# A change to a kernel

A Trainium2 kernel in raw Bass. Each change is traced through the code before it is run; then its result is given, and at the end why.

## The inputs

From the reference program:

~~~python
kernel_name = 'mk_rec_standalone_d1_rec_r8_22a765'
~~~

The reference program's inputs, by name, type and shape:

~~~text
r_numeric_feats: float32 [1024, 13]
r_user_input: int32 [1024]
r_item_input: int32 [1024]
r_categorical_feats: int32 [1024, 26]
L0_rec_user_emb: float32 [12500, 64]
L0_rec_item_emb: float32 [12500, 64]
L0_rec_cat_tables: float32 [26, 1250, 64]
L0_rec_num_W: float32 [13, 64]
L0_rec_num_b: float32 [13, 64]
L0_rec_Wc: float32 [4, 2624, 2624]
L0_rec_bc: float32 [4, 2624]
L0_rec_W0: float32 [2624, 1024]
L0_rec_b0: float32 [1024]
L0_rec_Wh: float32 [3, 1024, 1024]
L0_rec_bh: float32 [3, 1024]
L0_rec_Wf: float32 [3648, 1]
L0_rec_bf: float32 [1]
~~~

## The kernel

This version passes the check below. Parts that the changes do not touch are left out, as marked.

~~~python
import concourse.bass as bass
from concourse import mybir
from contextlib import ExitStack
P = 128
BATCH, HALVES = 1024, 2
HB = BATCH // HALVES
EMB, N_NUM, N_CAT, VOCAB, N_ROWS = 64, 13, 26, 1250, 12500
D = (2 + N_NUM + N_CAT) * EMB
MLP = 1024
NT = 21
GW = 3 * P
TAIL = 20
CAT_TILES = list(range(12)) + [18]
# ... lines 14 to 19 stand in the diff
NF = N_CAT + 2
NUMW = N_NUM * EMB
# ... lines 22 to 76 stand in the diff
    f32, f32r, i32 = mybir.dt.float32, mybir.dt.float32r, mybir.dt.int32
    ALU, ACT, AX = mybir.AluOpType, mybir.ActivationFunctionType, mybir.AxisListType
    with ExitStack() as ctx:
        def sb(name, shape, dt=f32):
            return ctx.enter_context(nc.sbuf_tensor(name, shape, dt))
        def sem(name):
            return ctx.enter_context(nc.semaphore(name))
        X = sb("X", [P, 3, NT, HB])
        F = sb("F", [P, HALVES, HB])
        x_hi, x_lo = sb("x_hi", [P, 3, HB], f32r), sb("x_lo", [P, 3, HB], f32r)
# ... lines 87 to 96 stand in the diff
        fold_T = sb("fold_T", [32, 7, P])
# ... lines 98 to 104 stand in the diff
        u_at = NT * HB - 6 * NUMW
        u_c = late[:, u_at:u_at + 2 * NUMW].rearrange("p (t c) -> p t c", t=2)
        u_raw = late[:, u_at + 2 * NUMW:u_at + 4 * NUMW].rearrange("p (t c) -> p t c", t=2)
        u_prod = late[:, u_at + 4 * NUMW:u_at + 6 * NUMW].rearrange("p (t c) -> p t c", t=2)
        early = X[:, 1, :, :].rearrange("p t b -> p (t b)")
# ... lines 110 to 112 left out
        ps = ctx.enter_context(nc.psum_tensor("ps", [P, 8, HB], f32))
        s_const = sem("s_const")
        s_idx = sem("s_idx")
        s_idx_ok = sem("s_idx_ok")
        s_rows = [sem(f"s_rows{i}") for i in range(2)]
        s_a_mm = sem("s_a_mm")
# ... lines 119 to 126 stand in the diff
        s_hi = sem("s_hi")
# ... lines 128 to 133 stand in the diff
        s_dve = sem("s_dve")
# ... lines 135 to 142 stand in the diff
            if ph.looped:
                with eng.Fori(0, 3) as r:
                    body(2 * r + 1, (ph.group0 + 1) % 2)
                    body(2 * r + 2, ph.group0 % 2)
            else:
                for g in range(1, len(ph.widths)):
                    body(g, (ph.group0 + g) % 2)
        def static(g):
            return isinstance(g, int)
        def width(ph, g):
            return group_width(ph, g) if static(g) else GW
        def out_tiles(ph, g):
            return ph.widths[g] // P if static(g) else 3
# ... lines 156 to 201 stand in the diff
        def _(sp):
            sp.dma_start(idx[:], idx_in).then_inc(s_idx, 16)
            sp.dma_start(idx_c, idx_cst).then_inc(s_idx, 16)
            sp.dma_start(F[:], feats).then_inc(s_const, 16)
            sp.dma_start(fold_w, fold).then_inc(s_const, 16)
            sp.dma_start(fold_T[:], fold_t).then_inc(s_const, 16)
            sp.dma_start(col[:], cols).then_inc(s_const, 16)
# ... lines 209 to 225 stand in the diff
                        src = stream[bass.ds(at + q * (3 * P * w), P * n * w)]
# ... lines 227 to 258 stand in the diff
                                table, j = (user, item)[f], N_CAT + f
                            else:
# ... lines 261 to 306 stand in the diff
                        s3 = 3 * ph.steps * g + 3 * q + 3 * ph.step0
# ... lines 308 to 321 stand in the diff
                            if t == "F":
                                src = F[:, ph.half, :]
# ... lines 324 to 336 stand in the diff
                                     bias=bf[0:1, 0:1]).then_inc(s_res, 1)
        @block.vector
        def _(dve):
            chain = [0]
            def link(ins):
                chain[0] += 1
# ... lines 343 to 345 left out
            nc.vector.sem_inc(s_out_tile, OUT0)
# ... lines 347 to 349 left out
            link(nc.vector.tensor_tensor(idx_f[:, 2], idx_f[:, 0], idx_f[:, 1], ALU.add))
            link(nc.vector.scalar_tensor_tensor(idx_f[:, 0], idx_f[:, 2], 0.0, idx_c[:, 1], ALU.max, ALU.min))
            nc.vector.tensor_tensor(idx_ok[:], idx_f[:, 0], idx_c[:, 2], ALU.add).then_inc(s_idx_ok, 1)
            dve.wait_ge(s_const, 16 * N_CONST)
            num, wf, bc = (sml[:, k * EMB:(k + 1) * EMB] for k in range(3))
# ... lines 355 to 377 stand in the diff
                    nc.vector.tensor_scalar(tile(ph.dst[0], ph.dst[1] + t), z, bias(ph, t), 0.0, ALU.add, ALU.max
                                            ).then_inc(s_part, 1)
                elif ph.kind == "logit" and g == 4 and m == 2:
                    nc.vector.scalar_tensor_tensor(tmp[0:UW, m % 2], z[0:UW, :], beta[:, 0:1], F[0:UW, ph.half, :],
                                                   ALU.add, ALU.mult).then_inc(s_part, 1)
                else:
                    k = in_order(ph, t) if ph.kind == "logit" else t
                    nc.vector.scalar_tensor_tensor(tmp[:, m % 2], z, bias(ph, k), tile(ph.x0, k),
# ... lines 386 to 394 stand in the diff
                    return
                dve.wait_ge(s_out_tile, t + (ph.tile0 + OUT0))
                if ph.kind == "relu_logit":
                    nc.vector.scalar_tensor_tensor(acc[:], tile(ph.dst[0], ph.dst[1] + t), wf_h(t), acc[:],
                                                   ALU.mult, ALU.add).then_inc(s_out_tile, 1)
                elif g == 4 and m == 2:
                    nc.vector.tensor_tensor(acc[0:UW, :], tmp[0:UW, m % 2], acc[0:UW, :], ALU.add
                                            ).then_inc(s_out_tile, 1)
                else:
                    nc.vector.scalar_tensor_tensor(acc[:], tmp[:, m % 2], wf_x(in_order(ph, t)), acc[:],
                                                   ALU.mult, ALU.add).then_inc(s_out_tile, 1)
            def wf_h(t):
                return col[:, 4 * NT + 32 + t:4 * NT + 33 + t]
            def wf_x(t):
                return col[:, 4 * NT + 40 + t:4 * NT + 41 + t]
# ... lines 410 to 420 stand in the diff
                        link(nc.vector.memset(acc[:], 0.0))
                    def step(q, b, first):
                        s3 = 3 * ph.steps * g + 3 * q + 3 * ph.step0
# ... lines 424 to 435 stand in the diff
                                src = F[rows, ph.half, :]
# ... lines 437 to 462 stand in the diff
                    pe.wait_ge(s_a, c - 1)
                for i in range(7):
# ... lines 465 to 500 stand in the diff
                        if ph.half == 1 and ph.name == "L0" and static(g) and g == 0 and static(q) and q == 3:
                            logit(0)
                        tiles = ph.c_tiles if b == "C" else [0, 1, 2]
# ... lines 504 to 520 stand in the diff
    import numpy as np
    import concourse.bacc as bacc
    from concourse.bass_utils import run_bass_kernel_spmd as run
    v = {k.replace("L0_rec_", "").replace("r_", "", 1) if k.startswith("r_") else k.replace("L0_rec_", ""):
# ... lines 525 to 532 left out
    rows = feature_rows()
    allr = np.concatenate(rows)
    Wc, W0, Wh = v["Wc"], v["W0"], v["Wh"]
# ... lines 536 to 538 left out
    def put(ph, tiles):
        at = 0
        for g in range(len(ph.widths)):
            w = group_width(ph, g)
            cut = [t[:, at:at + w] for t in tiles]
            at += w
# ... lines 545 to 551 stand in the diff
            put(ph, reorder(W0, rows[:12] + rows[18:20], np.arange(MLP)))
        elif ph.name[0] == "H":
            put(ph, [Wh[int(ph.name[1])][P * k:P * (k + 1)] for k in range(8)])
        elif ph.name == "L3":
# ... lines 556 to 558 left out
    stream = np.concatenate(parts)
    assert stream.size == STREAM, (stream.size, STREAM)
    num = np.zeros((7 * P, A_COLS), f4)
    n0 = 2 * EMB
    num[:NUMW, :7 * GW] = Wc[0][n0:n0 + NUMW][:, allr]
    num[:NUMW, 7 * GW:] = W0[n0:n0 + NUMW]
    num_rows = np.ascontiguousarray(num.reshape(7, P, A_CHUNKS, A_CW).transpose(2, 1, 0, 3))
    num_ej = n0 + np.arange(NUMW).reshape(N_NUM, EMB).T.reshape(-1)
    u_rows = np.ascontiguousarray(Wc[3][allr][:, num_ej].reshape(NT, P, NUMW))
    idx = np.concatenate([v["categorical_feats"], v["user_input"][:, None], v["item_input"][:, None]], axis=1)
    idx = np.ascontiguousarray(idx.reshape(8, P, NF).transpose(1, 0, 2).reshape(P, 8 * NF))
    size = np.array([VOCAB] * N_CAT + [N_ROWS] * 2, f4)
    base = np.array([VOCAB * j for j in range(N_CAT)] + [0, 0], f4)
    idx_cst = np.ascontiguousarray(np.broadcast_to(np.stack([np.tile(x, 8) for x in (size, size - 1, base)]),
                                                   (P, 3, 8 * NF)))
    fold = np.zeros((P, 7, P), f4)
# ... lines 575 to 583 left out
    feats = np.zeros((P, BATCH), f4)
    for c in (0, 64):
        feats[c:c + N_NUM] = v["numeric_feats"].T
        feats[c + N_NUM:c + N_FOLD] = 1.0
    feats = feats.reshape(P, HALVES, HB)
    wf = v["Wf"][:, 0]
    u_cst = np.ascontiguousarray(np.broadcast_to(
        np.stack([v["num_W"].T.reshape(-1), v["num_b"].T.reshape(-1), wf[num_ej]]), (P, 3, NUMW)))
    cols = np.zeros((P, 8 * NT), f4)
    for i in range(4):
        cols[:, i * NT:(i + 1) * NT] = v["bc"][i][allr].reshape(NT, P).T
    cols[:, 4 * NT:4 * NT + 8] = v["b0"].reshape(8, P).T
    for i in range(3):
        cols[:, 4 * NT + 8 * (i + 1):4 * NT + 8 * (i + 2)] = v["bh"][i].reshape(8, P).T
    cols[:, 4 * NT + 32:4 * NT + 40] = wf[D:].reshape(8, P).T
# ... lines 599 to 601 left out
    small = np.zeros((P, 3 * EMB + 1 + P + NT * UW), f4)
# ... lines 603 to 623 left out
~~~

## The check

Each version is built for the chip and then run in the instruction-level simulator with its race detector on. The run must end, and the outputs must be finite and agree with the reference within bounds. A version can fail by a data race, a semaphore race, a deadlock, NaN or inf, wrong values, a read of memory that it has not written, or a refusal by the build. The simulator fills memory that was never written with NaN and refuses most reads of bytes that still belong to an earlier tile.

## Change 1, to the kernel above

~~~diff
--- before.py
+++ after.py
@@ -14,6 +14,7 @@
 UI_TILE = 19
 NUM_TILES = [12, 13, 14, 15, 16, 17, TAIL]
 GATHERED = CAT_TILES + [UI_TILE]
+GS = 3
 A_COLS = 7 * GW + MLP
 A_CHUNKS = 16
 A_CW = A_COLS // A_CHUNKS
@@ -22,55 +23,58 @@
 UW = 32
 N_FOLD = 2 * N_NUM + 1
 class Phase:
-    def __init__(self, name, n_ab, c_tiles, widths, looped, kind):
-        self.name, self.n_ab, self.c_tiles, self.widths = name, n_ab, c_tiles, widths
-        self.looped, self.kind = looped, kind
-        self.steps = 2 * n_ab + 1
+    def __init__(self, name, k0, n_ab, c_tiles, widths, looped, kind, paired):
+        self.name, self.k0, self.n_ab, self.c_tiles, self.widths = name, k0, n_ab, c_tiles, widths
+        self.looped, self.kind, self.paired = looped, kind, paired
+        self.steps = 2 * n_ab + (1 if c_tiles else 0)
         self.folded = "F" in c_tiles
-        self.stacked = len(c_tiles) == 3
+        self.dma = {"A": 1, "B": 1, "C": 2 if self.folded else 1}
 def make_plan():
-    full = [GW] * 7
-    mlp = [GW, GW, 2 * P]
+    full, mlp, last = [GW] * 7, [GW, GW, 2 * P], [GW] * 5
+    folded, plain, hidden = [18, 19, "F"], [18, 19, TAIL], [6, 7]
     plan, step, group, tile, part = [], 0, 0, 0, 0
     fills = {"A": 0, "B": 0, "C": 0}
+    stream = 0
     for half in range(HALVES):
         x0, other = (0, 2) if half == 0 else (2, 0)
+        first = ([("L0a", 0, 1, [], full, False, "partial", 0, x0, 1),
+                  ("L0b", 6, 1, folded, full, True, "rest", 0, x0, 1)] if half == 0 else
+                 [("L0", 0, 2, folded, full, True, "first", EMB, x0, 1)])
         off = 0
-        for name, n_ab, c, widths, looped, kind, src, dst in (
-                ("L0", 2, [18, 19, "F"], full, True, "cross", x0, 1),
-                ("M0", 2, [18, 19, "F"], mlp, False, "relu", x0, (other, 0)),
-                ("H0", 1, [6, 7], mlp, False, "relu", (other, 0), (other, 8)),
-                ("H1", 1, [6, 7], mlp, False, "relu", (other, 8), (other, 0)),
-                ("H2", 1, [6, 7], mlp, False, "relu_logit", (other, 0), (other, 8)),
-                ("L1", 3, [18, 19, 20], full, True, "cross", 1, other),
-                ("L2", 3, [18, 19, 20], full, True, "cross", other, 1),
-                ("L3", 3, [18, 19, 20], [GW] * 5, False, "logit", 1, None)):
-            ph = Phase(name, n_ab, c, widths, looped, kind)
+        for *args, src, dst in first + [
+                ("M0", 0, 2, folded, mlp, False, "relu", 0, x0, (other, 0)),
+                ("H0", 0, 1, hidden, mlp, False, "relu", 0, (other, 0), (other, 8)),
+                ("H1", 0, 1, hidden, mlp, False, "relu", 0, (other, 8), (other, 0)),
+                ("H2", 0, 1, hidden, mlp, False, "relu_logit", 0, (other, 0), (other, 8)),
+                ("L1", 0, 3, plain, full, True, "cross", EMB, 1, other),
+                ("L2", 0, 3, plain, full, True, "cross", EMB, other, 1),
+                ("L3", 0, 3, plain, last, False, "logit", UW, 1, None)]:
+            ph = Phase(*args)
             ph.half, ph.x0 = half, x0
             ph.src = src if isinstance(src, tuple) else (src, 0)
             ph.dst = dst if isinstance(dst, tuple) else (dst, 0)
-            ph.step0, ph.group0, ph.tile0, ph.off = step, group, tile, off
+            ph.index, ph.step0, ph.group0, ph.tile0, ph.part0 = len(plan), step, group, tile, part
             ph.fills0 = dict(fills)
-            ph.index = len(plan)
-            ph.part0 = part
-            part += 0 if kind == "relu" else sum(widths) // P
-            ph.dma = {"A": 1, "B": 1, "C": 2 if ph.folded else 1}
+            if ph.name == "L0b":
+                ph.off, ph.sizes = 6 * P * GW, plan[-1].sizes
+            else:
+                ph.off = off
+                tiles = 14 if ph.name == "L0a" else 6 * ph.n_ab + (2 if ph.folded else len(ph.c_tiles))
+                ph.sizes = [P * tiles * group_width(ph, g) for g in range(len(ph.widths))]
+                off += sum(ph.sizes)
             plan.append(ph)
-            step += ph.steps * len(widths)
-            group += len(widths)
-            tile += sum(widths) // P
-            for b, n in (("A", n_ab), ("B", n_ab), ("C", 1)):
-                fills[b] += n * ph.dma[b] * len(widths)
-            if kind == "logit":
-                for b, n in (("A", n_ab), ("B", n_ab), ("C", 1)):
-                    fills[b] += n
-            for g in range(len(widths)):
-                off += group_size(ph, g)
-    return plan, off
+            n = len(ph.widths)
+            step += ph.steps * n
+            group += n
+            if ph.kind != "partial":
+                tile += sum(ph.widths) // P
+                part += 0 if ph.kind in ("relu", "first") else sum(ph.widths) // P
+            for b, k in (("A", ph.n_ab), ("B", ph.n_ab), ("C", 1 if ph.c_tiles else 0)):
+                fills[b] += k * (ph.dma[b] * n + (1 if ph.kind == "logit" else 0))
+        stream = off
+    return plan, stream
 def group_width(ph, g):
     return 2 * P if (ph.kind == "logit" and g == 4) else ph.widths[g]
-def group_size(ph, g):
-    return P * (6 * ph.n_ab + (2 if ph.folded else len(ph.c_tiles))) * group_width(ph, g)
 PLAN, STREAM = make_plan()
 def build(nc, stream, num_rows, u_rows, cat, user, item, idx_in, idx_cst, fold, fold_t, feats, u_cst,
           cols, small, out):
@@ -87,10 +91,11 @@
         w_hi, w_lo = sb("w_hi", [P, 3, GW], f32r), sb("w_lo", [P, 3, GW], f32r)
         raw = {b: sb("raw" + b, [P, 3, GW]) for b in "ABC"}
         A = sb("A", [P, A_COLS])
-        U = sb("U", [P, NT, UW])
-        G = sb("G", [P, 2, 4, P])
+        U = sb("U", [P, NT, 2 * UW])
+        G = sb("G", [P, GS, 4, P])
         acc = sb("acc", [P, HB])
         tmp = sb("tmp", [P, 2, HB])
+        swap = sb("swap", [P, HB])
         idx, idx_ok = sb("idx", [P, 8 * NF], i32), sb("idx_ok", [P, 8 * NF], i32)
         col = sb("col", [P, 8 * NT])
         sml = sb("sml", [UW, 3 * EMB])
@@ -98,7 +103,7 @@
         ident = sb("ident", [P, P])
         ones = col[:, 8 * NT - 1:8 * NT]
         beta = sb("beta", [UW, 1])
-        res = sb("res", [1, BATCH])
+        res = tmp[0:1, :, :].rearrange("p a b -> p (a b)")
         bf = sb("bf", [1, 1])
         late = X[:, 2, :, :].rearrange("p t b -> p (t b)")
         rows_buf = [late[:, i * 7 * A_CW:(i + 1) * 7 * A_CW].rearrange("p (t c) -> p t c", t=7) for i in range(2)]
@@ -119,8 +124,9 @@
         s_a = sem("s_a")
         s_uc = sem("s_uc")
         s_ur = [sem(f"s_ur{i}") for i in range(2)]
+        s_b1 = sem("s_b1")
         s_u = sem("s_u")
-        s_gather = [sem(f"s_gather{i}") for i in range(2)]
+        s_gather = [sem(f"s_gather{i}") for i in range(GS)]
         s_tp = sem("s_tp")
         s_x0 = sem("s_x0")
         s_raw = {b: sem("s_raw" + b) for b in "ABC"}
@@ -128,6 +134,9 @@
         s_lo = sem("s_lo")
         s_pe = sem("s_pe")
         s_out_tile = sem("s_out_tile")
+        s_early = sem("s_early")
+        s_swap = sem("s_swap")
+        s_sum = sem("s_sum")
         s_logit = sem("s_logit")
         s_res = sem("s_res")
         s_part = sem("s_part")
@@ -135,8 +144,9 @@
         s_stored = sem("s_stored")
         block = ctx.enter_context(nc.Block())
         N_CONST = 8
-        U_OPS = 7
-        U_DONE = 2 + U_OPS * NT
+        U_EARLY = 12
+        U_DONE = 2 + 2 * NT + 1
+        EARLY = 6
         LO0, PE0, OUT0 = 6, 3, 1
         def groups(eng, ph, body):
             body(0, ph.group0 % 2)
@@ -156,46 +166,59 @@
         def raw_count(ph, g, q, b):
             per = ph.dma[b]
             n = ph.n_ab if b != "C" else 1
-            nth = pair["i"] if b != "C" else 0
+            nth = turn["i"] if b != "C" else 0
             if ph.kind == "logit" and static(g) and g == 4:
                 return 16 * (ph.fills0[b] + 4 * n * per + 2 * (nth + 1))
             return 16 * per * n * g + 16 * per * nth + 16 * (ph.fills0[b] + per)
-        pair = {}
+        turn = {}
         def ab_loop(eng, ph, body, straight=False):
-            pair["i"] = 0
+            turn["i"] = 0
             body(0, "A", True)
             body(1, "B", False)
             if ph.n_ab > 2 and not straight:
                 with eng.Fori(1, ph.n_ab) as i:
-                    pair["i"] = i
+                    turn["i"] = i
                     body(2 * i, "A", False)
                     body(2 * i + 1, "B", False)
             else:
                 for i in range(1, ph.n_ab):
-                    pair["i"] = i
+                    turn["i"] = i
                     body(2 * i, "A", False)
                     body(2 * i + 1, "B", False)
         prep_at = {}
-        order = NUM_TILES + GATHERED
-        prep_at[(0, "L0", 0, 0)] = NUM_TILES + GATHERED[0:3]
-        for q in range(1, 5):
-            prep_at[(0, "L0", 0, q)] = GATHERED[3 * q:3 * q + 3]
-        later = list(GATHERED + NUM_TILES)
-        for g in range(1, 5):
-            for q in range(7):
-                if later:
-                    prep_at[(0, "L3", g, q)] = [later.pop(0)]
-        prep_list = []
+        a_preps = {2: 0, 5: 1, 8: 2, 11: 3, 14: 4, 15: 5}
+        for (g, q), i in {(1, 0): 6, (2, 0): 7, (2, 1): 8, (3, 0): 9, (4, 0): 10, (4, 1): 11, (5, 1): 12,
+                          (6, 0): 13}.items():
+            prep_at[(0, "L0a", g, q)] = [GATHERED[i]]
+        for i, t in enumerate(GATHERED):
+            prep_at[(0, "L3", 1 + 2 * i // 7, 2 * i % 7)] = [t]
+        for i, t in enumerate(NUM_TILES):
+            prep_at[(0, "L3", 1 + (4 * i + 1) // 7, (4 * i + 1) % 7)] = [t]
+        prep_at = dict(sorted(prep_at.items(), key=lambda kv: (kv[0][1] == "L3", kv[0])))
+        prep_list = [(0, t) for t in NUM_TILES + GATHERED[0:EARLY]]
         for key, tiles in prep_at.items():
             for t in tiles:
-                prep_list.append((0 if key[1] == "L0" else 1, t))
+                prep_list.append((0 if key[1] == "L0a" else 1, t))
         prep_no = {ht: n for n, ht in enumerate(prep_list)}
         gather_list = [ht for ht in prep_list if ht[1] in GATHERED]
         gather_no = {ht: n for n, ht in enumerate(gather_list)}
         def preps(ph, g, q):
             if not (static(g) and static(q)):
                 return []
-            return [(0 if ph.name == "L0" else 1, t) for t in prep_at.get((ph.half, ph.name, g, q), [])]
+            return [(0 if ph.name == "L0a" else 1, t) for t in prep_at.get((ph.half, ph.name, g, q), [])]
+        def prep_in(ph, g):
+            return static(g) and any(k[0:3] == (ph.half, ph.name, g) for k in prep_at)
+        def pair_width(ph, g):
+            return ph.paired if static(g) and g == len(ph.widths) - 1 else 0
+        def before_last(ph, g):
+            for _ in range(2):
+                g -= 1
+                if g < 0:
+                    if ph.index == 0:
+                        return None
+                    ph = PLAN[ph.index - 1]
+                    g = len(ph.widths) - 1
+            return ph, g
         def prepared(ph, tiles):
             return max(prep_no[(ph.half, t)] for t in tiles) + 1
         @block.sync
@@ -209,17 +232,28 @@
             sp.dma_start(sml[:], small[0:UW, 0:3 * EMB]).then_inc(s_const, 16)
             sp.dma_start(bf[:], small[0:1, 3 * EMB:3 * EMB + 1]).then_inc(s_const, 16)
             sp.dma_start(ident[:], small[:, 3 * EMB + 1:3 * EMB + 1 + P]).then_inc(s_const, 16)
-            sp.dma_start(U[:], small[:, 3 * EMB + 1 + P:3 * EMB + 1 + P + NT * UW].rearrange("p (t c) -> p t c", t=NT)).then_inc(s_const, 16)
+            sp.dma_start(U[:, :, 0:UW], small[:, 3 * EMB + 1 + P:3 * EMB + 1 + P + NT * UW].rearrange("p (t c) -> p t c", t=NT)).then_inc(s_const, 16)
+            sp.dma_start(u_c, u_cst[:, 0:2]).then_inc(s_uc, 16)
+            sp.dma_start(u_prod[:, 0], u_cst[:, 2]).then_inc(s_uc, 16)
+            def load_u(t):
+                if t >= 2:
+                    sp.wait_ge(s_u, 2 * (t - 2) + 3)
+                sp.dma_start(u_raw[:, t % 2], u_rows[t]).then_inc(s_ur[t % 2], 16)
             for c in range(A_CHUNKS):
                 if c >= 2:
                     sp.wait_ge(s_a_mm, c - 1)
                 sp.dma_start(rows_buf[c % 2], num_rows[c]).then_inc(s_rows[c % 2], 16)
+                if c < U_EARLY:
+                    load_u(c)
             for ph in PLAN:
                 def sp_group(g, parity, ph=ph):
                     w = width(ph, g)
-                    at = ph.off + (sum(group_size(ph, k) for k in range(g)) if static(g) else 0)
-                    if not static(g):
-                        at = group_size(ph, 0) * g + at
+                    at = ph.off + sum(ph.sizes[:g]) if static(g) else ph.sizes[0] * g + ph.off
+                    if ph.name == "L0a" and g >= 1:
+                        load_u(U_EARLY - 1 + g)
+                    if ph.name == "L0b" and static(g) and g == 0:
+                        for t in range(U_EARLY + 6, NT):
+                            load_u(t)
                     def fill(q, b, first):
                         sp.wait_ge(s_lo, 3 * ph.steps * g + 3 * q + (3 * ph.step0 + 3))
                         n = 2 if b == "C" and ph.folded else (len(ph.c_tiles) if b == "C" else 3)
@@ -227,32 +261,31 @@
                         sp.dma_start(raw[b][:, 0:n, 0:w], src.rearrange("(p t c) -> p t c", p=P, t=n)
                                      ).then_inc(s_raw[b], 16)
                         if b == "C" and ph.folded:
-                            if ph.index == 0 and static(g) and g == 0:
+                            if ph.name == "L0b" and static(g) and g == 0:
                                 sp.wait_ge(s_a, A_CHUNKS)
-                            a0 = 0 if ph.name == "L0" else 7 * GW
+                            a0 = 7 * GW if ph.name == "M0" else 0
                             sp.dma_start(raw[b][:, 2, 0:w], A[:, bass.ds(GW * g + a0, w)]).then_inc(s_raw[b], 16)
                         if ph.kind == "logit" and g == 4:
                             if ph.half == 0 and static(q) and q == 0:
                                 sp.wait_ge(s_u, U_DONE)
-                            sp.dma_start(raw[b][:, :, w:w + UW], U[:, bass.ds(3 * q, 3), :]).then_inc(s_raw[b], 16)
+                            sp.dma_start(raw[b][:, :, w:w + 2 * UW], U[:, bass.ds(3 * q, 3), :]).then_inc(s_raw[b], 16)
                     ab_loop(sp, ph, fill, straight=ph.kind == "logit")
-                    fill(2 * ph.n_ab, "C", False)
+                    if ph.c_tiles:
+                        fill(2 * ph.n_ab, "C", False)
                 groups(sp, ph, sp_group)
             sp.wait_ge(s_res, HALVES)
-            sp.dma_start(out, res[:]).then_inc(s_stored, 16)
+            sp.dma_start(out, res).then_inc(s_stored, 16)
             sp.wait_ge(s_stored, 16)
         @block.gpsimd
         def _(pool):
-            nc.gpsimd.dma_start(u_c, u_cst[:, 0:2]).then_inc(s_uc, 16)
-            nc.gpsimd.dma_start(u_prod[:, 0], u_cst[:, 2]).then_inc(s_uc, 16)
             pool.wait_ge(s_idx_ok, 1)
             def gather(half):
                 for h, t in gather_list:
                     if h != half:
                         continue
                     n = gather_no[(h, t)]
-                    if n >= 2:
-                        pool.wait_ge(s_tp, prep_no[gather_list[n - 2]] + 1)
+                    if n >= GS:
+                        pool.wait_ge(s_tp, prep_no[gather_list[n - GS]] + 1)
                     for c in range(4):
                         for f in range(2):
                             if t == UI_TILE:
@@ -261,46 +294,49 @@
                                 table, j = cat, 2 * CAT_TILES.index(t) + f
                             at = (4 * h + c) * NF + j
                             nc.gpsimd.indirect_dma_start(
-                                out=G[:, n % 2, c, f * EMB:(f + 1) * EMB], out_offset=None, in_=table,
+                                out=G[:, n % GS, c, f * EMB:(f + 1) * EMB], out_offset=None, in_=table,
                                 in_offset=bass.IndirectOffsetOnAxis(ap=idx_ok[:, at:at + 1], axis=0)
-                            ).then_inc(s_gather[n % 2], 16)
+                            ).then_inc(s_gather[n % GS], 16)
             gather(0)
-            nc.gpsimd.dma_start(u_raw[:, 0], u_rows[0]).then_inc(s_ur[0], 16)
-            pool.wait_ge(s_uc, 32)
-            nc.gpsimd.tensor_tensor(u_c[:, 0], u_c[:, 0], u_prod[:, 0], ALU.mult).then_inc(s_u, 1)
-            nc.gpsimd.tensor_tensor(u_c[:, 1], u_c[:, 1], u_prod[:, 0], ALU.mult).then_inc(s_u, 1)
-            pool.wait_ge(s_u, 2)
-            pool.wait_ge(s_const, 16 * N_CONST)
-            for t in range(NT):
-                pool.wait_ge(s_u, U_OPS * t + 2)
-                if t + 1 < NT:
-                    nc.gpsimd.dma_start(u_raw[:, (t + 1) % 2], u_rows[t + 1]).then_inc(s_ur[(t + 1) % 2], 16)
-                pool.wait_ge(s_ur[t % 2], 16 * (t // 2 + 1))
-                rows = u_raw[:, t % 2].unsqueeze(1).to_broadcast([P, 2, NUMW])
-                nc.gpsimd.tensor_tensor(u_prod, rows, u_c, ALU.mult).then_inc(s_u, 1)
-                half, n = NUMW // 2, 1
-                while half >= N_NUM:
-                    pool.wait_ge(s_u, U_OPS * t + 2 + n)
-                    dst = U[:, t, 0:2 * N_NUM].rearrange("p (a c) -> p a c", a=2) if half == N_NUM else u_prod[:, :, 0:half]
-                    nc.gpsimd.tensor_tensor(dst, u_prod[:, :, 0:half], u_prod[:, :, half:2 * half], ALU.add
-                                            ).then_inc(s_u, 1)
-                    half, n = half // 2, n + 1
             gather(1)
         @block.scalar
         def _(act):
             act.wait_ge(s_const, 16 * N_CONST)
-            nc.scalar.copy(res[0:1, 0:1], bf[:])
+            nc.scalar.copy(swap[0:1, 0:1], bf[:])
             def prep(h, t, ph):
                 n = prep_no[(h, t)]
                 act.wait_ge(s_tp, n + 1)
                 if n == NT:
                     act.wait_ge(s_out_tile, ph.tile0 + OUT0)
                 nc.scalar.copy(X[:, 0 if h == 0 else 2, t, :], ps[:, 6 + n % 2, :]).then_inc(s_x0, 1)
+            for t in NUM_TILES:
+                prep(0, t, PLAN[0])
+            for c in range(A_CHUNKS):
+                act.wait_ge(s_a_mm, c + 1)
+                nc.scalar.copy(A[:, c * A_CW:(c + 1) * A_CW], ps[:, c % 2, 0:A_CW]).then_inc(s_a, 1)
+                if c in a_preps:
+                    prep(0, GATHERED[a_preps[c]], PLAN[0])
+            act.wait_ge(s_b1, 1)
+            def take_early(g, parity):
+                for m in range(3):
+                    t = 3 * g + m
+                    nc.scalar.activation(X[:, 1, t, :], ps[:, 3 * parity + m, :], ACT.Identity,
+                                         bias=col[:, t:t + 1]).then_inc(s_early, 1)
+            swaps = [0]
+            def exchange(ph, parity):
+                z, pw = ps[:, 3 * parity + 2, :], ph.paired
+                act.wait_ge(s_out_tile, ph.tile0 + OUT0)
+                if pw == EMB:
+                    nc.scalar.copy(swap[pw:2 * pw, :], z[0:pw, :])
+                nc.scalar.copy(swap[0:pw, :], z[pw:2 * pw, :]).then_inc(s_swap, 1)
             for ph in PLAN:
                 buf, base = ph.src
-                prev = PLAN[ph.index - 1] if ph.index else None
-                def act_group(g, parity, ph=ph, buf=buf, base=base, prev=prev):
-                    w = width(ph, g)
+                def act_group(g, parity, ph=ph, buf=buf, base=base):
+                    w, pw = width(ph, g), pair_width(ph, g)
+                    if static(g) and g == 0:
+                        before = (PLAN[ph.index - 1], len(PLAN[ph.index - 1].widths) - 1) if ph.index else None
+                    else:
+                        before = (ph, g - 1)
                     def step(q, b, first):
                         for h, t in preps(ph, g, q):
                             prep(h, t, ph)
@@ -308,14 +344,22 @@
                         tiles = ph.c_tiles if b == "C" else [0, 1, 2]
                         act.wait_ge(s_raw[b], raw_count(ph, g, q, b))
                         if static(g) and g == 0:
-                            if ph.name in ("L0", "M0"):
-                                ready = [t for t in ph.c_tiles[0:2]] if b == "C" else [3 * q, 3 * q + 1, 3 * q + 2]
+                            if ph.name in ("L0", "L0a", "L0b", "M0"):
+                                ready = ph.c_tiles[0:2] if b == "C" else [ph.k0 + 3 * q + i for i in range(3)]
                                 act.wait_ge(s_x0, prepared(ph, ready))
                             elif b == "C":
                                 act.wait_ge(s_out_tile, ph.tile0 + OUT0)
                             else:
                                 writer = PLAN[ph.index - (5 if ph.name == "L1" else 1)]
                                 act.wait_ge(s_out_tile, 3 * q + (3 + writer.tile0 + OUT0))
+                        if static(q) and q == 1 and before is not None:
+                            bph, bg = before
+                            if bph.kind == "partial" or pair_width(bph, bg):
+                                act.wait_ge(s_pe, 3 * ph.steps * g + (3 * ph.step0 + PE0))
+                                if bph.kind == "partial":
+                                    take_early(bg, 1 - parity)
+                                else:
+                                    exchange(bph, 1 - parity)
                         for j, t in enumerate(tiles):
                             end = j == len(tiles) - 1
                             act.wait_ge(s_pe, s3 + (j - 2 + PE0))
@@ -324,13 +368,21 @@
                             elif b == "C":
                                 src = X[:, buf, base + t, :]
                             else:
-                                src = X[:, buf, bass.ds(3 * q + (base + t), 1), :].rearrange("p a b -> p (a b)")
+                                src = X[:, buf, bass.ds(3 * q + (base + ph.k0 + t), 1), :].rearrange("p a b -> p (a b)")
                             nc.scalar.copy(x_hi[:, j, :], src).then_inc(s_hi, 1)
-                            ww = w + UW if ph.kind == "logit" and w == 2 * P else w
-                            nc.scalar.copy(w_hi[:, j, 0:ww], raw[b][:, j, 0:ww]).then_inc(s_hi, 1 if not end or j == 2 else 3)
-                    ab_loop(act, ph, step, straight=bool(static(g) and any(k[0] == ph.half and k[1] == ph.name and k[2] == g for k in prep_at)))
-                    step(2 * ph.n_ab, "C", False)
+                            if pw:
+                                ww, pair = 2 * P + pw, slice(2 * P + pw, 2 * P + 2 * pw)
+                                nc.scalar.copy(w_lo[:, j, pair], raw[b][:, j, pair])
+                            else:
+                                ww = w
+                            nc.scalar.copy(w_hi[:, j, 0:ww], raw[b][:, j, 0:ww]).then_inc(s_hi, 3 if end and j == 1 else 1)
+                    ab_loop(act, ph, step, straight=prep_in(ph, g))
+                    if ph.c_tiles:
+                        step(2 * ph.n_ab, "C", False)
                 groups(act, ph, act_group)
+            last = PLAN[-1]
+            act.wait_ge(s_pe, 3 * (last.step0 + last.steps * 5) + PE0)
+            exchange(last, (last.group0 + 4) % 2)
             for h in range(HALVES):
                 act.wait_ge(s_logit, h + 1)
                 nc.scalar.activation(res[0:1, h * HB:(h + 1) * HB], ps[0:1, 7 - h, :], ACT.Sigmoid,
@@ -355,23 +407,47 @@
             link(nc.vector.tensor_tensor(wf, wf, bc, ALU.mult))
             link(nc.vector.tensor_tensor(num, num, wf, ALU.mult))
             link(nc.vector.tensor_reduce(beta[:], num, AX.X, ALU.add))
-            for c in range(A_CHUNKS):
-                dve.wait_ge(s_a_mm, c + 1)
-                nc.vector.tensor_copy(A[:, c * A_CW:(c + 1) * A_CW], ps[:, c % 2, 0:A_CW]).then_inc(s_a, 1)
+            nc.vector.tensor_scalar(col[:, 0:NT], col[:, 0:NT], 1.0, None, ALU.add).then_inc(s_b1, 1)
+            dve.wait_ge(s_uc, 32)
+            nc.vector.tensor_tensor(u_c[:, 0], u_c[:, 0], u_prod[:, 0], ALU.mult).then_inc(s_u, 1)
+            nc.vector.tensor_tensor(u_c[:, 1], u_c[:, 1], u_prod[:, 0], ALU.mult).then_inc(s_u, 1)
+            def make_u(t):
+                dve.wait_ge(s_ur[t % 2], 16 * (t // 2 + 1))
+                dve.wait_ge(s_u, 2 * t + 2)
+                rows = u_raw[:, t % 2].unsqueeze(1).to_broadcast([P, 2, NUMW])
+                nc.vector.tensor_tensor(u_prod, rows, u_c, ALU.mult).then_inc(s_u, 1)
+                dve.wait_ge(s_u, 2 * t + 3)
+                nc.vector.tensor_reduce(U[:, t, 0:2 * N_NUM], u_prod.rearrange("p a (j e) -> p (a j) e", e=EMB),
+                                        AX.X, ALU.add).then_inc(s_u, 1)
+            for t in range(U_EARLY):
+                make_u(t)
             def bias(ph, t):
-                at = {"L0": 0, "L1": NT, "L2": 2 * NT, "L3": 3 * NT, "M0": 4 * NT, "H0": 4 * NT + 8,
+                at = {"L0": 0, "L0b": 0, "L1": NT, "L2": 2 * NT, "L3": 3 * NT, "M0": 4 * NT, "H0": 4 * NT + 8,
                       "H1": 4 * NT + 16, "H2": 4 * NT + 24}[ph.name]
                 return col[:, bass.ds(at + t, 1)]
             def tile(b, k):
                 return X[:, b, bass.ds(k, 1), :].rearrange("p a b -> p (a b)")
             def in_order(ph, k):
                 return k if ph.kind != "logit" or k < 12 else k + 6
+            def halves(ph, parity):
+                n = 2 * EMB if ph.paired == EMB else ph.paired
+                pairs[0] += 1
+                dve.wait_ge(s_swap, pairs[0])
+                nc.vector.tensor_tensor(swap[0:n, :], ps[0:n, 3 * parity + 2, :], swap[0:n, :], ALU.add
+                                        ).then_inc(s_sum, 1)
+            pairs = [0]
             def take(ph, g, m, parity):
                 z = ps[:, 3 * parity + m, :]
+                if m == 2 and pair_width(ph, g):
+                    z = swap[:]
+                    dve.wait_ge(s_sum, pairs[0])
                 t = 3 * g + m
-                if ph.kind == "relu":
-                    if ph.name == "H0" and ph.half == 0 and t == 0:
-                        dve.wait_ge(s_u, U_DONE)
+                if ph.kind == "first":
+                    nc.vector.scalar_tensor_tensor(tile(1, t), z, bias(ph, t), tile(ph.x0, t), ALU.add, ALU.mult
+                                                   ).then_inc(s_out_tile, 1)
+                elif ph.kind == "rest":
+                    nc.vector.tensor_tensor(tmp[:, m % 2], z, tile(1, t), ALU.add).then_inc(s_part, 1)
+                elif ph.kind == "relu":
                     nc.vector.tensor_scalar(tile(ph.dst[0], ph.dst[1] + t), z, bias(ph, t), 0.0, ALU.add, ALU.max
                                             ).then_inc(s_out_tile, 1)
                 elif ph.kind == "relu_logit":
@@ -386,9 +462,13 @@
                                                    ALU.add, ALU.mult).then_inc(s_part, 1)
             def finish(ph, g, m):
                 t = 3 * g + m
-                if ph.kind == "relu":
+                if ph.kind in ("relu", "first"):
                     return
                 dve.wait_ge(s_part, t + (ph.part0 + 1))
+                if ph.kind == "rest":
+                    nc.vector.tensor_tensor(tile(1, t), tmp[:, m % 2], tile(ph.x0, t), ALU.mult
+                                            ).then_inc(s_out_tile, 1)
+                    return
                 if ph.kind == "cross":
                     nc.vector.tensor_tensor(tile(ph.dst[0], t), tmp[:, m % 2], tile(ph.src[0], t), ALU.add
                                             ).then_inc(s_out_tile, 1)
@@ -410,11 +490,18 @@
             for ph in PLAN:
                 buf, base = ph.src
                 def dve_group(g, parity, ph=ph, buf=buf, base=base):
-                    w = width(ph, g)
+                    w, pw = width(ph, g), pair_width(ph, g)
                     if static(g) and g == 0:
                         before = (PLAN[ph.index - 1], len(PLAN[ph.index - 1].widths) - 1) if ph.index else None
                     else:
                         before = (ph, g - 1)
+                    if ph.name == "L0a" and g >= 1:
+                        make_u(U_EARLY - 1 + g)
+                    if ph.name == "L0b" and static(g) and g == 0:
+                        for t in range(U_EARLY + 6, NT):
+                            make_u(t)
+                        dve.wait_ge(s_u, U_DONE - 1)
+                        nc.vector.tensor_copy(U[:, :, UW:2 * UW], U[:, :, 0:UW]).then_inc(s_u, 1)
                     if ph.name == "M0" and static(g) and g == 0:
                         if ph.half:
                             dve.wait_ge(s_logit, ph.half)
@@ -424,12 +511,17 @@
                         tiles = ph.c_tiles if b == "C" else [0, 1, 2]
                         for j, t in enumerate(tiles):
                             dve.wait_ge(s_hi, 6 * ph.steps * g + 6 * q + (6 * ph.step0 + 2 * j + 2))
-                            take_now = static(q) and q == 1 and before is not None and j < out_tiles(*before)
+                            take_now = (static(q) and q == 1 and before is not None and before[0].kind != "partial"
+                                        and j < out_tiles(*before))
                             if take_now:
                                 bph, bg = before
                                 if j == 0:
                                     dve.wait_ge(s_pe, 3 * ph.steps * g + (3 * ph.step0 + PE0))
+                                if ph.name == "L0b" and static(bg) and bg == 0 and j == 0:
+                                    dve.wait_ge(s_early, NT)
                                 take(bph, bg, j, 1 - parity)
+                                if j == 1 and pair_width(bph, bg):
+                                    halves(bph, 1 - parity)
                             stack = j == 2 and b == "C"
                             rows = slice(64, P) if stack else slice(0, P)
                             if t == "F":
@@ -437,26 +529,48 @@
                             elif b == "C":
                                 src = X[rows, buf, base + t, :]
                             else:
-                                src = X[:, buf, bass.ds(3 * q + (base + t), 1), :].rearrange("p a b -> p (a b)")
+                                src = X[:, buf, bass.ds(3 * q + (base + ph.k0 + t), 1), :].rearrange("p a b -> p (a b)")
                             dst = x_hi if stack else x_lo
                             nc.vector.tensor_tensor(dst[rows, j, :], src, x_hi[rows, j, :], ALU.subtract)
-                            ww = w + UW if ph.kind == "logit" and w == 2 * P else w
+                            ww = 2 * P + pw if pw else w
+                            if pw:
+                                nc.vector.tensor_tensor(w_hi[:, j, ww:ww + pw], raw[b][:, j, ww:ww + pw],
+                                                        w_hi[:, j, 2 * P:ww], ALU.subtract)
                             nc.vector.tensor_tensor(w_lo[:, j, 0:ww], raw[b][:, j, 0:ww], w_hi[:, j, 0:ww],
                                                     ALU.subtract).then_inc(s_lo, 1 if not (j == 1 and len(tiles) == 2) else 2)
                             if take_now:
                                 finish(bph, bg, j)
                     ab_loop(dve, ph, step)
-                    step(2 * ph.n_ab, "C", False)
+                    if ph.c_tiles:
+                        step(2 * ph.n_ab, "C", False)
                 groups(dve, ph, dve_group)
             last = PLAN[-1]
             dve.wait_ge(s_pe, 3 * (last.step0 + last.steps * 5) + PE0)
             for m in range(3):
+                if m == 2:
+                    halves(last, (last.group0 + 4) % 2)
                 take(last, 4, m, (last.group0 + 4) % 2)
                 finish(last, 4, m)
         @block.tensor
         def _(pe):
             nc.tensor.sem_inc(s_pe, PE0)
+            def prep(h, t):
+                n = prep_no[(h, t)]
+                if n >= 2:
+                    pe.wait_ge(s_x0, n - 1)
+                bank = ps[:, 6 + n % 2, :]
+                if t in GATHERED:
+                    k = gather_no[(h, t)]
+                    pe.wait_ge(s_gather[k % GS], 128 * (k // GS + 1))
+                    for c in range(4):
+                        mm = nc.tensor.transpose(bank[:, c * P:(c + 1) * P], G[:, k % GS, c, :], ident[:])
+                else:
+                    i = NUM_TILES.index(t)
+                    mm = nc.tensor.matmul(bank, fold_T[:, i, :], F[0:32, h, :], start=True, stop=True)
+                mm.then_inc(s_tp, 1)
             pe.wait_ge(s_const, 16 * N_CONST)
+            for t in NUM_TILES:
+                prep(0, t)
             for c in range(A_CHUNKS):
                 pe.wait_ge(s_rows[c % 2], 16 * (c // 2 + 1))
                 if c >= 2:
@@ -465,36 +579,27 @@
                     mm = nc.tensor.matmul(ps[:, c % 2, 0:A_CW], fold_w[:, i, :], rows_buf[c % 2][:, i, :],
                                           start=(i == 0), stop=(i == 6))
                 mm.then_inc(s_a_mm, 1)
+                if c in a_preps:
+                    prep(0, GATHERED[a_preps[c]])
             pe.wait_ge(s_a, A_CHUNKS)
-            def prep(h, t):
-                n = prep_no[(h, t)]
-                if n >= 2:
-                    pe.wait_ge(s_x0, n - 1)
-                bank = ps[:, 6 + n % 2, :]
-                if t in GATHERED:
-                    k = gather_no[(h, t)]
-                    pe.wait_ge(s_gather[k % 2], 128 * (k // 2 + 1))
-                    for c in range(4):
-                        mm = nc.tensor.transpose(bank[:, c * P:(c + 1) * P], G[:, k % 2, c, :], ident[:])
-                else:
-                    i = NUM_TILES.index(t)
-                    mm = nc.tensor.matmul(bank, fold_T[:, i, :], F[0:32, h, :], start=True, stop=True)
-                mm.then_inc(s_tp, 1)
             def logit(half):
                 if half == 0:
                     pe.wait_ge(s_x0, len(prep_list))
-                done = PLAN[(half + 1) * len(PLAN) // HALVES - 1]
+                done = [ph for ph in PLAN if ph.half == half][-1]
                 pe.wait_ge(s_out_tile, done.tile0 + 15 + OUT0)
                 nc.tensor.matmul(ps[0:1, 7 - half, :], ones, acc[:], start=True, stop=True).then_inc(s_logit, 1)
             for ph in PLAN:
                 def pe_group(g, parity, ph=ph):
                     mt = out_tiles(ph, g)
-                    if not (ph.index == 0 and static(g) and g == 0):
-                        if static(g):
-                            before = (3 * (g - 1) if g else -(PLAN[ph.index - 1].widths[-1] // P))
-                            pe.wait_ge(s_out_tile, ph.tile0 + before + OUT0)
+                    pw = pair_width(ph, g)
+                    if not static(g):
+                        pe.wait_ge(s_out_tile, 3 * g + (ph.tile0 - 3 + OUT0))
+                    elif before_last(ph, g) is not None:
+                        bph, bg = before_last(ph, g)
+                        if bph.kind == "partial":
+                            pe.wait_ge(s_early, 3 * bg + 3)
                         else:
-                            pe.wait_ge(s_out_tile, 3 * g + (ph.tile0 - 3 + OUT0))
+                            pe.wait_ge(s_out_tile, bph.tile0 + 3 * bg + out_tiles(bph, bg) + OUT0)
                     def step(q, b, first):
                         for h, t in preps(ph, g, q):
                             prep(h, t)
@@ -504,17 +609,26 @@
                         for j, t in enumerate(tiles):
                             pe.wait_ge(s_lo, 3 * ph.steps * g + 3 * q + (3 * ph.step0 + j + 1 + LO0))
                             stack = j == 2 and b == "C"
-                            end = b == "C" and j == len(tiles) - 1
+                            last_step = b == "C" or (not ph.c_tiles and q == 2 * ph.n_ab - 1)
+                            end = last_step and j == len(tiles) - 1
+                            if ph.name == "L0b" and static(g) and g == 0 and b == "C" and j == 0:
+                                pe.wait_ge(s_early, NT)
                             for m in range(mt):
                                 bank = ps[:, 3 * parity + m, :]
                                 cs = slice(m * P, (m + 1) * P)
-                                nc.tensor.matmul(bank, w_hi[:, j, cs], x_hi[:, j, :], start=(first and j == 0), stop=False)
-                                mm = nc.tensor.matmul(bank, w_lo[:, j, cs], x_hi[:, j, :], start=False, stop=(end and stack))
+                                paired = m == 2 and pw
+                                mm = nc.tensor.matmul(bank, w_hi[:, j, cs], x_hi[:, j, :], start=(first and j == 0),
+                                                      stop=bool(end and stack and paired))
+                                if not paired:
+                                    mm = nc.tensor.matmul(bank, w_lo[:, j, cs], x_hi[:, j, :], start=False,
+                                                          stop=(end and stack))
                                 if not stack:
-                                    mm = nc.tensor.matmul(bank, w_hi[:, j, cs], x_lo[:, j, :], start=False, stop=end)
+                                    mm = nc.tensor.matmul(bank, (w_lo if paired else w_hi)[:, j, cs], x_lo[:, j, :],
+                                                          start=False, stop=end)
                             mm.then_inc(s_pe, 2 if (end and j == 1) else 1)
-                    ab_loop(pe, ph, step, straight=bool(static(g) and any(k[0] == ph.half and k[1] == ph.name and k[2] == g for k in prep_at)))
-                    step(2 * ph.n_ab, "C", False)
+                    ab_loop(pe, ph, step, straight=prep_in(ph, g))
+                    if ph.c_tiles:
+                        step(2 * ph.n_ab, "C", False)
                 groups(pe, ph, pe_group)
             logit(1)
 def kernel(**inputs):
@@ -545,7 +659,7 @@
             n = len(cut)
             for q in range(0, n, 3):
                 parts.append(np.stack(cut[q:q + 3], axis=1).reshape(-1))
-    for ph in PLAN[:len(PLAN) // 2]:
+    for ph in [ph for ph in PLAN if ph.half == 1]:
         if ph.name == "L0":
             put(ph, reorder(Wc[0], rows[:12] + rows[18:20], allr))
         elif ph.name == "M0":
~~~

### Trace

1. The diff in order.
- `GS = 3`; `Phase` gains `k0`, `paired`; half 0's L0 becomes L0a (tiles 0-5, no C step) and L0b (6-11 plus C); offsets and fill counts are recomputed.
- `U` grows to 2*UW columns, `G` to three slots, `swap` is new, and `res` becomes a view of `tmp`.
- New semaphores are `s_b1`, `s_early`, `s_swap` and `s_sum`, and a third `s_gather`. `U_DONE`, the prep placement, `pair_width` and `before_last` change.
- Sync loads the U rows. GpSimd only gathers.
- Scalar evacuates `A`, takes the L0a banks (`take_early`) and does `exchange`.
- Vector computes U (`make_u`) and runs `halves`, with new kinds "first" and "rest".
- PE does preps early, and skips one matmul per slot for a paired tile.
- Host: the put loop takes the half 1 phases.

2. SBUF space. The change is +2688 (U) +2048 (G) +2048 (swap) -4096 (res) = +2688 bytes per partition. The visible total is X 129024, F 4096, x 12288, w 9216, raw 13824, A 14848, U 5376, G 6144, acc 2048, tmp 4096, swap 2048, idx 1792, col 672, sml 768, fold_T 3584, ident 512, beta and bf 8: 210344. The Trainium skill's SBUF page gives about 208 KiB usable, 212992 bytes. `fold_w` and `idx_c` are used without `[:]`, as views are, but their lines are left out. The sum fits by the printed lines.

3. U pipeline: can it lock or race? `load_u(t)` waits `s_u >= 2*(t-2)+3`, the product of t-2, which is the last read of that `u_raw` slot. t=2 waits 3, t=11 waits 21, t=20 waits 39. Vector makes 0..11 before the phases, 12..17 in L0a g=1..6, 18..20 at L0b g=0 before any step. Each load waits only for a product that earlier Vector work gives. Counts: 2 + 42 = 44, the copy makes 45 = `U_DONE`. The wait `s_u >= U_DONE - 1` precedes the duplicate copy. `u_prod` is rewritten only after `s_u >= 2*t+2`, the preceding reduce. Each `s_ur` has one load in flight. Closed.

4. Preps. `a_preps` gives GATHERED 0..5 and L0a gives 6..13; the last is UI_TILE at (6,0). `L0a` reads tiles 0..5, `L0b` uses `k0 = 6`. Scalar and PE hold preps in the same order, in banks 6 and 7, while the chunks use banks 0 and 1. A gather waits for the transpose of n-3 before it reuses a slot, so `128 * (k // GS + 1)` cannot be met by later gathers. Closed.

5. L0a drain. At q=1 of the next group Scalar waits `s_pe` for the old group, then writes X[:,1,t] with bias `col + 1`. The write of `col` precedes `s_b1`, which Scalar awaits. PE at L0a g=2 waits `s_early >= 3`. At L0b g=0 it waits 18, and before the C step waits `NT` = 21, so g=1's banks are free. L0b g=1 is a loop body, so Vector's `static(bg) and bg == 0` wait for `s_early` is not emitted; is X[:,1] ready there? Its `s_pe` wait for all of g=0 follows PE's wait for 21. Closed.

6. Paired arithmetic, where `pw` is nonzero. Scalar puts rounded `raw` into `w_lo[pair]`, Vector puts the residue into `w_hi[pair]`. Outside the stacked tile of the C step, the lower `pw` rows of the bank collect hi*x_hi + lo*x_lo and the next `pw` rows lo*x_hi + hi*x_lo. The sum of the two halves is the full product. Slot reuse: Scalar's `s_pe` wait for the same j of the preceding step covers the added write to `w_lo`, and `s_hi` then `s_lo` carry both writes to PE. Increments per step stay 6 in `s_hi`. Sound on its own terms.

7. `exchange` and `halves`. `s_out_tile >= tile0 + OUT0` means all earlier uses of `swap` have ended. `s_swap` orders Scalar's PSUM reads before Vector's add, `s_sum` orders the add before the take, and Vector meanwhile takes only banks 0 and 1 of the group. For L3, `pw` = 32: `swap[0:32]` gets rows 32..63 and `halves` adds rows 0..31. L3 is not looped, so g=4 is an int and pairing is used on every engine. Closed for L3.

8. Do the `EMB` phases use pairing on every engine as well? The test is `return ph.paired if static(g) and g == len(ph.widths) - 1 else 0`, with `static` as `isinstance(g, int)`. L0 of half 1, L1 and L2 are built with `full, True`, hence looped with seven widths. `groups` runs `body(0, ...)`, then `with eng.Fori(0, 3) as r: body(2 * r + 1, ...)`, `body(2 * r + 2, ...)`. Group 6 is the second body at r = 2, so its `g` is a loop expression, not an int. Hence `pw = 0` there on Scalar, Vector and PE. `ww = w`, `w_lo` is the residue over all 384 columns, and `paired` is falsy, so all three matmuls are issued. Bank 3*parity+2 thus holds the complete z of tile 20 in all 128 rows.

9. Who drains that bank? The next phase's g=0, where `before = (PLAN[ph.index - 1], len(...widths) - 1)`: bg is the int 6. Now `pair_width(bph, 6)` is 64. Scalar runs `exchange`: `swap[64:128] <- z[0:64]`, `swap[0:64] <- z[64:128]`. Vector runs `halves`, `swap = z + swap`, and `take` uses `z = swap[:]`. So row i receives z[i] + z[i+64].

10. Could the upper half be zero, making that sum right? Tile 20 holds half of D = 41*64 = 20.5 tiles. The stacked C step overwrites `x_hi[64:128]` with the residue of those rows, which is right only if rows 64..127 of tile 20 repeat rows 0..63. `feats` is likewise put at 0 and 64. The next layer needs outputs repeated in the same way, and the weight columns come through `allr`, whose use the diff leaves alone. The paired form too reads `raw[pair]` as a copy of the lower columns. `feature_rows` is left out, but these uses require equal halves. The sum is therefore 2z, where z is wanted.

11. Effect. In L1 of half 0, tile 20 gets (2z + b) * x0 + x; L2 and half 1's L0 do likewise, and L3 reads the result. Those 64 features feed every later cross layer and the logit of every sample. The values stay finite. No wait depends on the arithmetic, and `s_swap` and `s_sum` counts agree with `pairs`, so the run ends. Half 0's L0b has `paired` 0 and is unharmed.

12. Weighing. The drain and the U pipeline close by their waits, and space is narrow but fits. The mismatch of steps 8 and 9 is met on every schedule: the producer of group 6 is traced with a symbolic index, its consumer with the int 6. The forecast is finite outputs that disagree with the reference, the remaining doubt being the size of the bound and the host lines left out.

Verdict before the run: it gives wrong values (chance of passing: 9 in 100).

### Result

The version failed with a data race.

~~~text
RaceCondition: Single-core race (core 0)
WRITE(tmp) without proper synchronization with prior op WRITE(tmp) which is DVE instruction #2954, but this WRITE is only synchronized with DVE instructions through #2953.
Prior Instruction I-12648 : DVE TensorScalarPtr wait:S[s_pe]>=1263 out=[dt.float32@tmp_set:[[1024, 128], [1, 512]]] in=[dt.float32@ps_set:[[4096, 128], [1, 512]], dt.float32@col_set+81:[[168, 128], [1, 1]], dt.float32@X_set+30720:[[32256, 128], [1, 512]]] op0=AluOpType.add reverse0=False op1=AluOpType.mult reverse1=False apply_transpose=False is_tensor_scalar_addr=False is_scalar_tensor_tensor=True is_tensor_tensor_scan=False negate_second_output=False  update:S[s_part]++1
Current Instruction I-6830 : ACT Activation wait:S[s_logit]>=1 out=[dt.float32@tmp_set:[[1024, 1], [1, 512]]] in=[dt.float32@ps_set+3584:[[4096, 1], [1, 512]], dt.float32@bf_set:[[1, 1], [1, 1]], 1, 0] func=ActivationFunctionType.Sigmoid  update:S[s_res]++1
~~~

## Trying a fix

The prior line is Vector's take of half 1's L3, g=4, m=0: `col_set+81` is 3*21+18, and it writes `tmp[:, 0]`. The current line is Scalar's sigmoid for h=0. The change made `res` a view of `tmp`, so it writes `tmp[0:1, 0]`, yet `s_logit>=1` covers only half 0. `exchange(last)` orders Scalar behind earlier Vector work, through #2953, not these last takes and finishes. The repair must place both sigmoids behind them: `logit(1)` waits for all 15 tiles, so `s_logit >= HALVES` does, and `res` can stay a view. Steps 8 and 9 also hold: group 6 is produced unpaired and drained as paired, doubling tile 20. Peeling groups 5 and 6 gives every engine an int, which keeps the pairing.

~~~diff
--- before.py
+++ after.py
@@ -152,7 +152,9 @@
             body(0, ph.group0 % 2)
             if ph.looped:
-                with eng.Fori(0, 3) as r:
+                with eng.Fori(0, 2) as r:
                     body(2 * r + 1, (ph.group0 + 1) % 2)
                     body(2 * r + 2, ph.group0 % 2)
+                body(5, (ph.group0 + 5) % 2)
+                body(6, ph.group0 % 2)
             else:
                 for g in range(1, len(ph.widths)):
@@ -384,6 +386,6 @@
             act.wait_ge(s_pe, 3 * (last.step0 + last.steps * 5) + PE0)
             exchange(last, (last.group0 + 4) % 2)
+            act.wait_ge(s_logit, HALVES)
             for h in range(HALVES):
-                act.wait_ge(s_logit, h + 1)
                 nc.scalar.activation(res[0:1, h * HB:(h + 1) * HB], ps[0:1, 7 - h, :], ACT.Sigmoid,
                                      bias=bf[0:1, 0:1]).then_inc(s_res, 1)
~~~

`s_logit >= 2` follows every finish of the last group, so both writes of `res` come after all uses of `tmp`, and no producer waits for Scalar there. Two loop passes plus groups 5 and 6 keep six bodies, their parities and all counts, and no buffer grows. New risks are the first real use of the `EMB` pairing, the longer unrolled program and left-out host lines. L3 has already run the same scheme with 32 rows, which favours a pass. Chance of passing: 82 in 100.

The patched version gave wrong values.

~~~text
output 0 (1024, 1): relative error 8.932e-01 (under 2e-2 is asked for); farthest at (0, 0): 1.0 for 0.0
~~~

### A second try, on top of the first

The race is gone. The run ends, and wrong values that it hid now show. The likely cause is the order inside a U row. Host `num_ej` is `n0 + np.arange(NUMW).reshape(N_NUM, EMB).T.reshape(-1)`, and `u_cst` takes `num_W.T` and `num_b.T`: position e*13+j holds feature j, element e. The old halving from 832 down to 13 kept j as the remainder. The change's `(j e)` with e=64 sums 64 neighbours, which mix all 13 features, so L3's numeric share of every logit is wrong. The repair can gather stride 13. There a and j no longer merge into one dim, so each a gets its own reduce. Mending the kernel, rather than the host order, leaves the uses of `num_ej` alone. Only the second reduce increments `s_u`, which keeps 2*t+2.

~~~diff
--- before.py
+++ after.py
@@ -420,5 +420,7 @@
                 nc.vector.tensor_tensor(u_prod, rows, u_c, ALU.mult).then_inc(s_u, 1)
                 dve.wait_ge(s_u, 2 * t + 3)
-                nc.vector.tensor_reduce(U[:, t, 0:2 * N_NUM], u_prod.rearrange("p a (j e) -> p (a j) e", e=EMB),
+                nc.vector.tensor_reduce(U[:, t, 0:N_NUM], u_prod[:, 0].rearrange("p (e j) -> p j e", j=N_NUM),
+                                        AX.X, ALU.add)
+                nc.vector.tensor_reduce(U[:, t, N_NUM:2 * N_NUM], u_prod[:, 1].rearrange("p (e j) -> p j e", j=N_NUM),
                                         AX.X, ALU.add).then_inc(s_u, 1)
             for t in range(U_EARLY):
~~~

Each U column now sums the 64 elements of one feature, as the old halving did, so the 26 columns meet the right rows of `F`. Counts up to `U_DONE` and all buffers stay. The first reduce has no increment of its own but precedes, on the same engine, the one that has; `w_hi` and `w_lo` rely on the same. The risks are the permuted input pattern and another value fault still hidden; the retraced phases, offsets and pairing show none. Chance of passing: 86 in 100.

The patched version passed the check.

The run confirms the reduce order: with it the values agree (not run on a chip). The first try's wait cures the race, delaying half 0's Sigmoid until `logit(1)`. Peeling was never tested alone, and gives up one of three loop passes. The host packing is another place to mend, but `num_ej` and the `num_W.T` and `num_b.T` in `u_cst` would have to change together. The first try's "`exchange(last)` orders Scalar behind earlier Vector work, through #2953" is false: that order comes from the preceding `s_pe` wait, through `s_lo`; `exchange` reaches only L3's start.

## Why change 1 failed

Two writes of the same bytes need an order; the message itself states this rule. In the earlier kernel `res` was its own tensor, so waiting `h + 1` was enough.

The value fault has a rule too: a reduction must group its elements as the host packed them. The old halving kept each feature apart at every width, because each half is a multiple of `N_NUM`. For the pairing, both sides must decide alike; before the change no group was paired at `EMB`, so a symbolic index could not split them.

A chip is exposed to the race too. The Trainium skill's overview says that engines run in parallel and synchronize only through semaphores. `take` could overwrite half 0's first-row results, or `finish` could fold Sigmoid values into `acc`. Whether the timing hits is not run.

The trace in hindsight. Step 2 met the place and counted it only as bytes: "-4096 (res)". No step asked who else uses those bytes at the end. Step 7 checked `swap`, and step 12 forecast finite outputs where the run stopped at a race. Setting `act.wait_ge(s_logit, h + 1)` at h=0 beside `tmp[:, m % 2]` in the final `take` would have shown it.

Steps 8 and 9 hold by the printed code, and the patched version removes that mismatch, though no run isolated it. The run of the first try did give wrong values, but that was not by this fault: the groups were already peeled there.

Step 3 checked the waits of U but not its order. Writing out one index, e*13+j, beside the `(j e)` of the reduce would have shown that fault, which the last run bears out.

To carry over. When a tensor becomes a view of a scratch buffer, list every late access to that scratch and check that each write through the view is ordered after the earlier accesses of the same bytes, not only after an event of an earlier half. When a reduction is rewritten, check its index order against the host's packing as well as its waits.
